# A change to a kernel

A Trainium2 kernel in raw Bass. Each change is traced through the code before it is run; then its result is given, and at the end why.

## The inputs

From the reference program:

~~~python
kernel_name = 'mk_seq_preln_d1_jaxref_r8_1d0f19'
_drawn_inputs = setup_inputs
def setup_inputs(seed: int=0):
    np.random.seed(seed)
    _w = jnp.asarray
    def _L0_attn_setup():
        import jax, jax.numpy as jnp
        import numpy as np
        B, T, D, H = (2, 256, 128, 16)
        DH = D // H
        ROPE_BASE = 10000.0
        def _rope(Xh, cos, sin):
            x0 = Xh[..., 0::2]
            x1 = Xh[..., 1::2]
            r0 = cos * x0 - sin * x1
            r1 = sin * x0 + cos * x1
            return jnp.stack((r0, r1), axis=-1).reshape(Xh.shape)
        key = jax.random.key(seed)
        ks = jax.random.split(key, 5)
        s = 1.0 / np.sqrt(D)
        return {'X': jax.random.normal(ks[0], (B, T, D), dtype=jnp.float32), 'W_q': jax.random.normal(ks[1], (D, D), dtype=jnp.float32) * s, 'W_k': jax.random.normal(ks[2], (D, D), dtype=jnp.float32) * s, 'W_v': jax.random.normal(ks[3], (D, D), dtype=jnp.float32) * s, 'W_o': jax.random.normal(ks[4], (D, D), dtype=jnp.float32) * s}
    _L0_attn_in = _L0_attn_setup()
    def _L0_ffn_setup():
        import jax, jax.numpy as jnp
        import numpy as np
        DIM = 128
        HIDDEN = 384
        SCALE = 1.0 / 127.0
        def _dequant(w_int, dtype):
            return w_int.astype(dtype) * jnp.asarray(SCALE, dtype)
        key = jax.random.key(seed)
        k_x, k_g, k_u, k_d = jax.random.split(key, 4)
        x = jax.random.normal(k_x, (4, 256, DIM), dtype=jnp.float32)
        w_gate = jax.random.randint(k_g, (HIDDEN, DIM), -127, 128, dtype=jnp.int32)
        w_up = jax.random.randint(k_u, (HIDDEN, DIM), -127, 128, dtype=jnp.int32)
        w_down = jax.random.randint(k_d, (DIM, HIDDEN), -127, 128, dtype=jnp.int32)
        return {'x': x, 'w_gate': w_gate, 'w_up': w_up, 'w_down': w_down}
    _L0_ffn_in = _L0_ffn_setup()
    _d = {'L0_attn_X': _L0_attn_in['X'], 'L0_attn_W_q': _L0_attn_in['W_q'], 'L0_attn_W_k': _L0_attn_in['W_k'], 'L0_attn_W_v': _L0_attn_in['W_v'], 'L0_attn_W_o': _L0_attn_in['W_o'], 'L0_ffn_w_gate': _L0_ffn_in['w_gate'], 'L0_ffn_w_up': _L0_ffn_in['w_up'], 'L0_ffn_w_down': _L0_ffn_in['w_down']}
    _x0 = _d['L0_attn_X']
    _d['L0_attn_X'] = jax.random.normal(jax.random.fold_in(jax.random.key(seed), 1), (4, 512, 128), dtype=_x0.dtype)
    del _x0
    return _d
def setup_inputs(seed=0):
    import zlib
    import numpy as np
    out = dict(_drawn_inputs(seed))
    spreads = {}
    factors = {}
    for name, (base, spread) in spreads.items():
        noise = np.random.default_rng([zlib.crc32(name.encode()), seed]).standard_normal(out[name].shape)
        drawn = base * np.exp(spread * noise) if base else spread * noise
        out[name] = jnp.asarray(drawn.astype(out[name].dtype))
    for name, factor in factors.items():
        out[name] = (out[name] * factor).astype(out[name].dtype)
    return out
~~~

## The kernel

This version passes the check below. Parts that the changes do not touch are left out, as marked.

~~~python
from contextlib import ExitStack
import concourse.bass as bass
from concourse import mybir
B, T, D = 4, 512, 128
H, DH = 16, 8
P = 128
NB = T // P
HID = 384
NC = HID // P
UH = 4
G = H // UH
EPS = 1e-5
SCALE = float(DH) ** -0.5
W_SCALE = 1.0 / 127.0
MASKED = -1e30
RUNS = [(3, 0), (2, 1), (1, 2)]
TERMS = sum(n for n, _ in RUNS)
XR = TERMS * DH
MR = 3
HP = H // 2
GP = UH // 2
Q = 64
QB = T // Q
NAT = ([[(j, a, 1)] for j in range(7, 3, -1) for a in range(GP)] + [[(3, 0, GP)], [(2, 0, GP)],
       [(1, 0, GP), (0, 0, GP)]])
STS = ([[(a, QB - kb, 0)] * (kb > 0) + [(a, kb, Q * kb)] for a in range(GP) for kb in range(4)]
       + [[(0, 4, 0), (1, 4, T // 2)]])
NN, NS = len(NAT), len(STS)
def back(seq, k):
    return next(d for d in range(1, len(seq)) if seq[k - d] == seq[k])
NAT_BANKS, ST_BANKS = 3, 2
NAT_SEQ = [k % NAT_BANKS for k in range(G * NN)]
ST_SEQ = [k % ST_BANKS for k in range(G * NS)]
PLACE = {(a, kb): (n, c) for n, pieces in enumerate(STS) for a, kb, c in pieces}
SLOT = [0, 1, 2, 1]
WARM = [14, 8]
POS = 11
HB, HT = NB // 2, T // 2
SQ = T // 32
PROJ_BANK = [1, 0, 1, 0]
ST_AT = 7
ST_STEP = (0, 1, 3, 4, 5, 6, 7, 9, 10)
PV_ORDER = (0, 1, 2, 3, 7, 6, 5, 4)
PV_AT = (10, 10, 10, 10, 10, 10, 10, 10)
MAX_AT = 1
M_AT = (10, 10, 10, 10)
def turned_at(p):
    for i in range(NS):
        if ST_AT + ST_STEP[i] in (p, p + POS):
            return (ST_AT + ST_STEP[i]) // POS, i
    return None
LATE = [i for i in range(NS) if ST_AT + ST_STEP[i] >= POS]
PE_AT = {"q": (0, 0), "q_swap": (0, 3), "k": (0, 4), "k_swap": (0, 7), "w_o": (1, 4), "xn2_T": (2, 2), "gate0":
         (2, 4), "up0": (2, 5), "gate1": (2, 7), "up1": (2, 8), "gate2": (2, 10), "up2": (3, 2), "down0": (3,
         5), "down1": (3, 7), "down2": (3, 7), "down3": (3, 7), "xn_T": 4, "v": 7}
DVE_AT = {"q": (0, 0), "q_swap": (0, 3), "k": (0, 6), "turn1": (0, 10), "k_swap": (0, 8), "norm1": (1, 0),
# ... lines 57 to 59 left out
POOL_ORDER = [["causal0", "q_sum", "causal1", "q_rest", "causal2", "q_last", "k_sum", "k_rest"],
# ... lines 61 to 63 left out
STAGES = ["sum", "rest", "last"]
ACT_AT = {"max": 1, "q0": (0, 7), "q1": (0, 8), "values": (1, 0), "k0": (0, 9), "k1": (1, 4), "xn2_T": (2, 2),
          "tanh0": (2, 5), "tanh1": (2, 7), "tanh2": (2, 10), "xn_T": 5, "v": 10}
def layer_kernel(nc, X_d, w_proj_d, w_ffn_d, ident_d, const_d, out_d):
    PROJ_TURN = sorted(range(4), key=lambda n: PE_AT[("q", "q_swap", "k", "k_swap")[n]])
    F32, BF16, I32 = mybir.dt.float32, mybir.dt.bfloat16, mybir.dt.int32
    ALU, ACT, AX = mybir.AluOpType, mybir.ActivationFunctionType, mybir.AxisListType
    x_v = X_d.rearrange("b (i p) d -> b p i d", p=P)
    out_v = out_d.rearrange("b (i p) d -> b p i d", p=P)
    q_scr = nc.dram_tensor("q_scr", [B, D, TERMS, T], BF16, kind="Internal").ap()
    k_scr = nc.dram_tensor("k_scr", [B, D, TERMS, T], BF16, kind="Internal").ap()
    ctx = ExitStack()
    with ctx:
        def sb(name, shape, dt=F32):
            return ctx.enter_context(nc.sbuf_tensor(name, shape, dt))
        def sem(name):
            return ctx.enter_context(nc.semaphore(name))
        def bank(name):
            return ctx.enter_context(nc.psum_tensor(name, [P, T], F32))
# ... lines 83 to 91 left out
        qx, kx = sb("qx", [P, HP, T], BF16), sb("kx", [P, HP, T], BF16)
        qs, ks = sb("qs", [P, 2 * GP, QB, 2, Q], BF16), sb("ks", [P, 2 * GP, QB, 2, Q], BF16)
        stats, mean_var = sb("stats", [P, B * NB, 6]), sb("mean_var", [P, B * NB, 2])
        rstd = sb("rstd", [P, B * NB])
# ... lines 96 to 101 left out
        v_nat = sb("v_nat", [P, B, QB, HP, DH])
        v_aug = sb("v_aug", [P, QB, HP, 32])
        pick = sb("pick", [P, 2, 3, 2, P], BF16)
        m_row = sb("m_row", [P, 2, UH * NB])
# ... lines 106 to 108 left out
        mT = sb("mT", [3 * UH * NB, P], BF16)
        pT = sb("pT", [P, 3, NS, T])
        o_tok, o_nat = sb("o_tok", [P, 2, SQ, 2, 2 * DH]), sb("o_nat", [P, SQ, 2, 2, DH])
        denom = sb("denom", [P, 2, SQ, 2])
        oT = sb("oT", [P, T])
        x2, xn2, xn2T = sb("x2", [P, NB, D]), sb("xn2", [P, NB, D]), sb("xn2T", [P, T])
        th, gated = sb("th", [P, T]), sb("gated", [P, T])
        hT = sb("hT", [P, NC, T])
        nat_b = [bank(f"nat{n}") for n in range(NAT_BANKS)]
        st_b = [bank(f"st{n}") for n in range(ST_BANKS)]
        o_b = bank("o")
        m_b = [bank("misc0"), bank("misc1")]
        wo_b, x2t_b = (st_b[0], st_b[1]), (nat_b[2], o_b)
        gu_b = [(m_b[1], m_b[0], nat_b[0]), (nat_b[1], st_b[0], st_b[1])]
        down_b = x2t_b
        L = B - 1
        pick_b = [(o_b, m_b[1]), (st_b[0], st_b[1])]
        x0_in, x_in, w_in, wi_in = sem("x0_in"), sem("x_in"), sem("w_in"), sem("wi_in")
        c_in, id_in = sem("c_in"), sem("id_in")
        ones_in, scr_q, scr_k = sem("ones_in"), sem("scr_q"), sem("scr_k")
        q_in, k_in = [sem("q_in0"), sem("q_in1")], [sem("k_in0"), sem("k_in1")]
        qs_in, ks_in = [sem("qs_in0"), sem("qs_in1")], [sem("ks_in0"), sem("ks_in1")]
        m_in = [sem("m_in0"), sem("m_in1")]
        stored = sem("stored")
        nat_done, st_done, pv_done, mt_done = sem("nat_done"), sem("st_done"), sem("pv_done"), sem("mt_done")
        xt_done, proj_done = sem("xt_done"), sem("proj_done")
        v_done = sem("v_done")
        wo_done, x2t_done, gu_done, down_done = sem("wo_done"), sem("x2t_done"), sem("gu_done"), sem("down_done")
        picked = sem("picked")
        max_done, rot_done, const_done = sem("max_done"), sem("rot_done"), sem("const_done")
        ln1, ln2, xn_done, xn2_done = sem("ln1"), sem("ln2"), sem("xn_done"), sem("xn2_done")
        ot_done, denom_done, onat_done, oT_done = sem("ot_done"), sem("denom_done"), sem("onat_done"), sem("oT_done")
        x2_done = sem("x2_done")
        gated_done, h_done, y_done = sem("gated_done"), sem("h_done"), sem("y_done")
# ... lines 143 to 146 left out
        qs_clear = sem("qs_clear")
        clear_done, mp, mask_done = sem("clear_done"), sem("mp"), sem("mask_done")
        split = [sem("split_q"), sem("split_k")]
        va_done, rs1_done, rs2_done = sem("va_done"), sem("rs1_done"), sem("rs2_done")
        MASKS = 6
        CLEARED = 11
        MP, SPLIT = 4, 5
        def loads(b, g):
            return 2 * b + (0, 1, 1, 2)[g]
        block = ctx.enter_context(nc.Block())
        @block.tensor
        def _(pe):
            def nat_step(u, g, i):
                out = nat_b[NAT_SEQ[g * NN + i]]
                ago = back(NAT_SEQ, g * NN + i)
                if not (isinstance(u, int) and u * NN + i < ago):
# ... lines 163 to 168 left out
                for m, (j, a0, n) in enumerate(NAT[i]):
                    pe.matmul(o3[m][:, :, Q * j:Q * j + Q], ident16[:, :],
                              mask16[:, :].unsqueeze(1).broadcast_to([P, n, Q]) if n > 1 else mask16[:, :].unsqueeze(1),
                              start=(m == 0), stop=False, skip_group_check=True)
                for m, (j, a0, n) in enumerate(NAT[i]):
                    for a in range(n):
                        mm = pe.matmul(o3[m][:, a, :],
                                       qs[:, GP * (g % 2) + a0 + a, j, :, :].rearrange("p s r -> p (s r)"),
                                       kx[:, GP * g + a0 + a, 0:Q * j + Q],
                                       start=False, stop=True, skip_group_check=True)
                mm.then_inc(nat_done, 1)
            def st_step(u, b, g, i):
                if i == 0:
                    first = isinstance(b, int) and b == 0
                    if first and g == 0:
                        pe.wait_ge(act_in, 9)
                        pe.wait_ge(ones_in, 32)
                    else:
                        pe.wait_ge(ks_in[g % 2], 32 * loads(b, g))
                    pe.wait_ge(m_in[g % 2], 32 * (G // 2 * b + g // 2 + 1))
                ago = back(ST_SEQ, g * NS + i)
                if not (isinstance(u, int) and u * NS + i < ago):
                    pe.wait_ge(exp_done, u * NS + i + 1 - ago)
                for a, kb, c in STS[i]:
                    mm = pe.matmul(st_b[ST_SEQ[g * NS + i]][:, c:c + T - Q * kb],
                                   ks[:, GP * (g % 2) + a, kb, :, :].rearrange("p s r -> p (s r)"),
                                   qx[:, GP * g + a, Q * kb:T], start=True, stop=True)
                mm.then_inc(st_done, 1)
            def pv_step(b, t, kb):
                need = 6 if kb == 4 else 4
                pe.wait_ge(mask_done, MASKS * (G * b + 2 * t + 1) + need)
                if kb == 0 and t == 0:
                    pe.wait_ge(va_done, b + 1)
                if kb == 0 and not (isinstance(b, int) and b == 0 and t == 0):
                    pe.wait_ge(ot_done, 2 * b + t)
                for a in range(2 * GP):
                    n, c = PLACE[a % GP, kb]
                    mm = pe.matmul(o_b[32 * a:32 * a + 32, Q * kb:T], v_aug[:, kb, 2 * GP * t + a, :],
                                   pT[:, SLOT[2 * t + a // GP], n, c:c + T - Q * kb],
                                   start=(kb == 0), stop=(kb == PV_ORDER[-1]), skip_group_check=True)
                if kb == PV_ORDER[-1]:
                    mm.then_inc(pv_done, 1)
            def max_T(u):
                n = MP * (u + 1) if isinstance(u, int) else pe.to_reg(MP * (u + 1))
                pe.wait_ge(const_done, 1)
                pe.wait_ge(mp, n)
                pe.transpose(m_b[0][:, 0:P // 2].bitcast(BF16), m_pad[:, :], ident16[:, :]).then_inc(mt_done, 1)
            def four_T(out, src, done):
                for i in range(NB):
                    mm = pe.transpose(out[:, P * i:P * i + P], src(i), ident[:, :])
                mm.then_inc(done, 1)
            def xn_T(b):
                pe.wait_ge(xn_done, b + 1)
                if b:
                    pe.wait_ge(xtc_done, b)
                four_T(m_b[1], lambda i: xn[:, NB * b + i, :], xt_done)
            def project(b, n):
                pe.matmul(m_b[PROJ_BANK[n]][:, :], w_proj[:, n, :], xnT[:, b, :], start=True,
                          stop=True).then_inc(proj_done, 1)
            def values(b):
                if b:
                    pe.wait_ge(vc_done, b)
                for kb in range(QB):
                    for s in range(2):
                        mm = pe.matmul(m_b[0][Q * s:Q * s + Q, Q * kb:Q * kb + Q], xnT[:, b, Q * kb:Q * kb + Q],
                                       w_proj[:, 4, Q * s:Q * s + Q], start=True, stop=True)
                mm.then_inc(v_done, 1)
            def w_o(b):
                pe.wait_ge(oT_done, b + 1)
                for i in range(NB):
                    mm = pe.matmul(m_b[0][:, P * i:P * i + P], oT[:, P * i:P * i + P], w_proj[:, 5, :],
                                   start=True, stop=True)
                mm.then_inc(wo_done, 1)
            def xn2_T(b):
                pe.wait_ge(xn2_done, 2 * b + 2)
                four_T(m_b[1], lambda i: xn2[:, i, :], x2t_done)
            def gate_up(b, c, n):
                pe.matmul(m_b[n][:, :], w_ffn[:, n, P * c:P * c + P], xn2T[:, :],
                          start=True, stop=True).then_inc(gu_done, 1)
            def down(b, i):
                if i == 0:
                    pe.wait_ge(h_done, NC * b + NC)
                for c in range(NC):
                    mm = pe.matmul(m_b[1][:, P * i:P * i + P], hT[:, c, P * i:P * i + P],
                                   w_ffn[:, 2, P * c:P * c + P], start=(c == 0), stop=(c == NC - 1))
                if i == NB - 1:
                    mm.then_inc(down_done, 1)
            def body(b, first, last):
                for g in range(G):
                    u = b * G + g
                    for p in range(POS):
# ... lines 260 to 341 left out
                        for n, kb in enumerate(PV_ORDER):
                            if POS * (g % 2) + p == PV_AT[n] and not (first and g < 2):
                                pv_step(b if g > 1 else b - 1, 0 if g > 1 else 1, kb)
            def keep_warm(n, out):
                for i in range(WARM[n]):
                    pe.matmul(out[:, :], minus[:, 0:P], minus[:, :], start=True, stop=True)
# ... lines 348 to 363 left out
            for w, n in ((0, 0), (1, 0), (0, 1), (0, 2), (1, 1), (1, 2)):
                pe.wait_ge(split[w], min(2 * n + 2, SPLIT))
                for pair in range(2):
                    mm = pe.matmul(pick_b[w][pair][:, :], pick[:, w, n, pair, :], parts[:, w, n, :],
                                   start=(n == 0), stop=(n == 2), skip_group_check=True)
                if n == 2:
                    mm.then_inc(picked, 1)
            pe.wait_ge(const_done, 2)
            pe.wait_ge(act_in, 3)
            for i in range(NN):
                if i == 1:
                    pe.wait_ge(dve_in, 3)
                nat_step(0, 0, i)
                if i == 8:
                    pe.wait_ge(act_in, 5)
                    xn_T(1)
            pe.wait_ge(xtc_done, 2)
            pe.wait_ge(vc_done, 1)
            values(1)
            body(0, True, False)
            for b in range(1, B - 1):
                body(b, False, False)
            body(B - 1, False, True)
            for i in LATE:
                st_step(B * G - 1, L, G - 1, i)
            for kb in PV_ORDER:
                pv_step(L, 1, kb)
            def turn_half(out, src, half, done):
                for i in range(HB):
                    mm = pe.transpose(out[:, P * i:P * i + P], src(HB * half + i), ident[:, :])
                mm.then_inc(done, 1)
            for half in range(2):
                pe.wait_ge(oT_done, L + half + 1)
                for i in range(HB):
                    k = P * (HB * half + i)
                    mm = pe.matmul(wo_b[half][:, P * i:P * i + P], oT[:, k:k + P], w_proj[:, 5, :],
                                   start=True, stop=True)
                mm.then_inc(wo_done, 1)
            keep_warm(1, down_b[0])
            for half in range(2):
                if half == 0:
                    pe.wait_ge(xn2_done, 2 * L + 1)
                    turn_half(x2t_b[0], lambda i: xn2[:, i, :], 0, x2t_done)
                pe.wait_ge(x2tc_done, L + half + 1)
                for c in range(NC):
                    if half == 0 and c == NC - 1:
                        pe.wait_ge(xn2_done, 2 * L + 2)
                        turn_half(x2t_b[1], lambda i: xn2[:, i, :], 1, x2t_done)
                    for n in range(2):
                        pe.matmul(gu_b[half][c][:, HT * n:HT * n + HT], w_ffn[:, n, P * c:P * c + P],
                                  xn2T[:, HT * half:HT * half + HT], start=True, stop=True).then_inc(gu_done, 1)
            for half in range(2):
                pe.wait_ge(h_done, NC * (L + half + 1))
                for i in range(HB):
                    k = P * (HB * half + i)
                    for c in range(NC):
                        mm = pe.matmul(down_b[half][:, P * i:P * i + P], hT[:, c, k:k + P],
                                       w_ffn[:, 2, P * c:P * c + P], start=(c == 0), stop=(c == NC - 1))
                mm.then_inc(down_done, 1)
        @block.vector
        def _(dve):
            def row_max(u, g, i):
                dve.wait_ge(nat_done, u * NN + i + 1)
                c = 0
                for j, a0, n in NAT[i]:
                    w = Q * (j + 1)
                    last = dve.reduce_max(m_row[:, g % 2, QB * a0 + j:QB * (a0 + n - 1) + j + 1:QB],
                                          nat_b[NAT_SEQ[g * NN + i]][:, c:c + n * w].rearrange("p (a k) -> p a k", a=n),
                                          AX.X)
                    c += n * w
                last.then_inc(max_done, 1)
            def split_max(u, g, step):
# ... lines 436 to 450 left out
                op.then_inc(mp, 1)
            def spread(src, st, step, tiles=NB):
                for i in range(tiles):
                    last = dve.bn_stats(st(i), src(i))
                if step is not None:
                    last.then_inc(step, 1)
            def means(n, st, mv, step, tiles=NB):
                n = n if isinstance(n, int) else dve.to_reg(n)
                dve.wait_ge(x0_in, 16)
                dve.wait_ge(step, n)
                for i in range(tiles):
                    last = dve.bn_aggr(mv(i), st(i))
                last.then_inc(step, 1)
            def centre(dst, src, mv, rs, done, tiles=NB):
                for i in range(tiles):
                    last = dve.tensor_scalar(dst(i), src(i), mv(i)[:, 0:1], rs(i), ALU.subtract, ALU.mult)
                last.then_inc(done, 1)
            def spread1(i0, tiles, turn):
                spread(lambda i: x_sb[:, i0 + i, :], lambda i: stats[:, i0 + i, :], ln1, tiles)
            def means1(i0, tiles, turn):
                means(2 * turn + 1, lambda i: stats[:, i0 + i, :], lambda i: mean_var[:, i0 + i, :], ln1, tiles)
            def centre1():
                dve.wait_ge(rs1_done, 2)
                centre(lambda i: xn[:, i, :], lambda i: x_sb[:, i, :],
                       lambda i: mean_var[:, i, :], lambda i: rstd[:, i:i + 1], xn_done)
            def spread2(b):
                dve.wait_ge(x2_done, b + 1)
                spread(lambda i: x2[:, i, :], lambda i: stats2[:, i, :], ln2)
            def means2(b):
                means(2 * b + 1, lambda i: stats2[:, i, :], lambda i: mean_var2[:, i, :], ln2)
            def centre2(b, half):
                dve.wait_ge(rs2_done, 2 * b + 2)
                k = NB // 2 * half
                centre(lambda i: xn2[:, k + i, :], lambda i: x2[:, k + i, :], lambda i: mean_var2[:, k + i, :],
                       lambda i: rstd2[:, k + i:k + i + 1], xn2_done, NB // 2)
            def rotate(b, n):
                turn = n if isinstance(b, int) and b == 0 else PROJ_TURN.index(n)
                dve.wait_ge(proj_done, 4 * b + turn + 1)
                if n % 2 == 0 and not (isinstance(b, int) and b == 0):
                    dve.wait_ge(split[n // 2], SPLIT * (b - 1) + 1)
                dve.tensor_tensor(rot[:, n, :], m_b[PROJ_BANK[n]][:, :], cos if n % 2 == 0 else sin,
                                  ALU.mult).then_inc(rot_done, 1)
            def squares(t, k):
                return o_tok[:, t, k, :, :].rearrange("p k s e -> p (k s e)")
            def turn(t, k):
                dve.transpose(squares(t, k), o_b[:, 32 * k.start:32 * k.stop]).then_inc(ot_done, 1)
            def invert(t, k, n):
                dve.wait_ge(ot_done, n)
                dve.reciprocal(denom[:, t, k, :], o_tok[:, t, k, :, DH]).then_inc(denom_done, 1)
            def divide(t, k, n):
                dve.wait_ge(denom_done, n)
                dve.tensor_tensor(o_nat[:, k, t, :, :], o_tok[:, t, k, :, 0:DH],
                                  denom[:, t, k, :].unsqueeze(3).broadcast_to([P, k.stop - k.start, 2, DH]),
                                  ALU.mult).then_inc(onat_done, 1)
            def turn_back(k, n):
                dve.wait_ge(onat_done, n)
                dve.transpose(oT[:, 32 * k.start:32 * k.stop],
                              o_nat[:, k, :, :, :].rearrange("p k t s e -> p (k t s e)")).then_inc(oT_done, 1)
            ALL = slice(0, SQ)
            def turn_pair(b, t):
                dve.wait_ge(pv_done, 2 * b + t + 1)
                turn(t, ALL)
            def normalise(b, t):
                invert(t, ALL, 2 * b + t + 1)
                divide(t, ALL, 2 * b + t + 1)
            def add_x(b):
                dve.wait_ge(wo_done, b + 1)
                xs = x_sb[:, :, :].rearrange("p (b n) d -> p b (n d)", b=B)
                dve.tensor_tensor(x2[:, :, :].rearrange("p i d -> p (i d)"), m_b[0][:, :], xs[:, b, :],
                                  ALU.add).then_inc(x2_done, 1)
            def hidden_gate(b, c):
                dve.wait_ge(tanh_done, NC * b + c + 1)
                if c:
                    dve.wait_ge(h_done, NC * b + c)
                dve.scalar_tensor_tensor(gated[:, :], th[:, :], 1.0, m_b[0][:, :], ALU.add,
                                         ALU.mult).then_inc(gated_done, 1)
            def hidden_up(b, c):
                dve.wait_ge(gated_done, NC * b + c + 1)
                dve.wait_ge(gu_done, 2 * (NC * b + c) + 2)
                dve.scalar_tensor_tensor(hT[:, c, :], gated[:, :], 0.5, m_b[1][:, :], ALU.mult,
                                         ALU.mult).then_inc(h_done, 1)
            def add_y(b):
                dve.wait_ge(down_done, b + 1)
                x2f = x2[:, :, :].rearrange("p i d -> p (i d)")
                dve.tensor_tensor(x2f, m_b[1][:, :], x2f, ALU.add).then_inc(y_done, 1)
            def body(b, first, last):
                for g in range(G):
                    u = b * G + g
                    for p in range(POS):
                        if not (last and g == G - 1):
                            row_max(u + 1, (g + 1) % G, p)
                        for step in range(MP):
                            if M_AT[step] == p and p < POS and not (last and g == G - 1):
                                split_max(u + 1, (g + 1) % G, step)
                            if M_AT[step] == p + POS:
                                split_max(u, g, step)
                        if first and g == 0 and p == 8:
                            spread1(2 * NB, 2 * NB, 2)
                        if first and g == 0 and p == 9:
                            means1(2 * NB, 2 * NB, 2)
                        if first and g == 1 and p == 10:
                            dve.wait_ge(wi_in, 16)
                            dve.tensor_scalar(w_ffn[:, :, :], w_int[:, :, :], W_SCALE, None,
                                              ALU.mult).then_inc(const_done, 1)
                        for n, name in enumerate(("q", "q_swap", "k", "k_swap")):
                            if not last and (g, p) == DVE_AT[name]:
                                rotate(b + 1, n)
                        if not first:
                            if (g, p) == DVE_AT["turn1"]:
                                turn_pair(b - 1, 1)
                            if (g, p) == DVE_AT["norm1"]:
                                normalise(b - 1, 1)
                            if (g, p) == DVE_AT["back"]:
                                turn_back(ALL, 2 * b)
                            if (g, p) == DVE_AT["add_x"]:
                                add_x(b - 1)
                            if (g, p) == DVE_AT["spread"]:
                                spread2(b - 1)
                            if (g, p) == DVE_AT["means"]:
                                means2(b - 1)
                            for half in range(2):
                                if (g, p) == DVE_AT[f"centre{half}"]:
                                    centre2(b - 1, half)
                        for c in range(NC):
                            if not first:
                                if (g, p) == DVE_AT[f"gate{c}"]:
                                    hidden_gate(b - 1, c)
                                if (g, p) == DVE_AT[f"up{c}"]:
                                    hidden_up(b - 1, c)
                        if (g, p) == DVE_AT["turn0"]:
                            turn_pair(b, 0)
                        if (g, p) == DVE_AT["add_y"] and not first:
                            add_y(b - 1)
                        if (g, p) == DVE_AT["norm0"]:
                            normalise(b, 0)
            def rotated():
                dve.wait_ge(rot_done, 4)
                dve.tensor_tensor(rest[:, 1, :], rot[:, 2, :], rot[:, 3, :], ALU.add).then_inc(split[1], 1)
            def left(n):
                dve.wait_ge(split[1], 2 * n + 2)
                dve.tensor_tensor(parts[:, 1, 2, :] if n else rest[:, 1, :], rest[:, 1, :], parts[:, 1, n, :],
                                  ALU.subtract).then_inc(split[1], 1)
# ... lines 593 to 600 left out
            dve.wait_ge(x_in, 16)
            spread(lambda i: x_sb[:, NB + i, :], lambda i: stats[:, NB + i, :], None, HB)
            left(0)
            spread(lambda i: x_sb[:, NB + HB + i, :], lambda i: stats[:, NB + HB + i, :], ln1, HB)
            left(1)
            means1(NB, NB, 1)
            def blocks_of(w, a, s):
                return pick_b[w][a][Q * s:Q * s + XR, :].rearrange("p (j r) -> p j r", j=QB)
# ... lines 609 to 614 left out
            for i in range(NN):
                row_max(0, 0, i)
            for step in range(MP):
                if M_AT[step] < POS:
                    split_max(0, 0, step)
            body(0, True, False)
            for b in range(1, B - 1):
                body(b, False, False)
            body(B - 1, False, True)
            def half_of(t, half):
                return t[:, HT * half:HT * half + HT]
            def blocks(half):
                return slice(HB * half, HB * half + HB)
            early, late = slice(0, SQ // 2), slice(SQ // 2, SQ)
            n = 2 * L + 2
            dve.wait_ge(pv_done, 2 * B)
            turn(1, early)
            turn(1, late)
            invert(1, early, n)
            invert(1, late, n + 1)
            divide(1, early, n)
            divide(1, late, n + 1)
            turn_back(early, n)
            turn_back(late, n + 1)
            dve.wait_ge(stored, 16 * L)
            for half in range(2):
                k = HB * half
                dve.wait_ge(wo_done, L + half + 1)
                dve.tensor_tensor(x2[:, blocks(half), :].rearrange("p i d -> p (i d)"), wo_b[half][:, 0:HT],
                                  x_sb[:, NB * L + k:NB * L + k + HB, :].rearrange("p i d -> p (i d)"),
                                  ALU.add).then_inc(x2_done, 1)
                dve.wait_ge(x2_done, L + half + 1)
                spread(lambda i: x2[:, k + i, :], lambda i: stats2[:, k + i, :], ln2, HB)
                means(2 * (L + half) + 1, lambda i: stats2[:, k + i, :], lambda i: mean_var2[:, k + i, :], ln2, HB)
            for half in range(2):
                dve.wait_ge(rs2_done, 2 * (L + half) + 2)
                k = HB * half
                centre(lambda i: xn2[:, k + i, :], lambda i: x2[:, k + i, :], lambda i: mean_var2[:, k + i, :],
                       lambda i: rstd2[:, k + i:k + i + 1], xn2_done, HB)
            for half in range(2):
                for c in range(NC):
                    n = NC * (L + half) + c + 1
                    th_h, gu = half_of(rot[:, c, :], half), gu_b[half][c]
                    dve.wait_ge(tanh_done, n)
                    dve.scalar_tensor_tensor(th_h, th_h, 1.0, gu[:, 0:HT], ALU.add,
                                             ALU.mult).then_inc(gated_done, 1)
                    dve.wait_ge(gated_done, n)
                    dve.scalar_tensor_tensor(half_of(hT[:, c, :], half), th_h, 0.5, gu[:, HT:T], ALU.mult,
                                             ALU.mult).then_inc(h_done, 1)
            for half in range(2):
                dve.wait_ge(down_done, L + half + 1)
                y = x2[:, blocks(half), :].rearrange("p i d -> p (i d)")
                dve.tensor_tensor(y, down_b[half][:, 0:HT], y, ALU.add).then_inc(y_done, 1)
        @block.scalar
        def _(act):
            def exp_step(u, b, g, i):
                act.wait_ge(st_done, u * NS + i + 1)
                b0 = isinstance(b, int) and b == 0
                if i == 0 and not (b0 and g < 3):
                    act.wait_ge(pv_done, 2 * b + (-1, 0, 0, 1)[g])
                if i == 0 and b0 and g == 2:
                    act.wait_ge(const_done, 3)
                act.activation(pT[:, SLOT[g], i, :], st_b[ST_SEQ[g * NS + i]][:, :], ACT.Exp,
                               scale=SCALE).then_inc(exp_done, 1)
            def copy_out(dst, src, wait, n, done):
                act.wait_ge(wait, n)
                act.activation(dst, src, ACT.Copy).then_inc(done, 1)
            def max_rows(u, b, g):
                if not (isinstance(u, int) and u == 0):
                    act.wait_ge(m_in[(g - 1) % 2], 32 * (G // 2 * b + (g + 1) // 2))
                copy_out(mT[:, :], m_b[0][0:3 * UH * NB, 0:P // 2].bitcast(BF16), mt_done, u + 1, mtc_done)
            def xn_T(b):
                copy_out(xnT[:, b, :], m_b[1][:, :], xt_done, b + 1, xtc_done)
            def v_copy(b):
                copy_out(v_nat[:, b, :, :, :].rearrange("p k h e -> p (k h e)"), m_b[0][:, :], v_done, b + 1, vc_done)
            def cast(b, w, n):
                done = split[w]
                act.wait_ge(done, SPLIT * b + 2 * n + 1)
                if n == 0 and not (isinstance(b, int) and b == 0):
                    act.wait_ge((scr_q, scr_k)[w], 16 * len(RUNS) * (b + 1))
                act.activation(parts[:, w, n, :], rest[:, w, :], ACT.Copy).then_inc(done, 1)
            def lay_values(b, first):
                act.wait_ge(vc_done, 1 if first else B)
                if first:
                    act.wait_ge(clear_done, CLEARED)
                else:
                    act.wait_ge(pv_done, 2 * b)
                va = v_aug[:, :, :, :].rearrange("p k h e -> p (k h) e")
                vn = v_nat[:, :, :, :, :].rearrange("p b k h e -> p b (k h) e")
                for s in range(2):
                    rows = slice(Q * s, Q * s + Q)
                    last = act.activation(va[rows, :, 16 * s:16 * s + DH], vn[rows, b, :, :], ACT.Copy)
                last.then_inc(va_done, 1)
            def xn2_T(b):
                copy_out(xn2T[:, :], m_b[1][:, :], x2t_done, b + 1, x2tc_done)
            def tanh(b, c):
                act.wait_ge(gu_done, 2 * (NC * b + c) + 1)
                act.activation(th[:, :], m_b[0][:, :], ACT.Tanh, scale=0.5).then_inc(tanh_done, 1)
            def body(b, first, last):
                for g in range(G):
                    u = b * G + g
                    for p in range(POS):
                        if p == ACT_AT["max"]:
                            max_rows(u, b, g)
                        if (g, p) == ACT_AT["values"]:
                            lay_values(b, first)
                        for n in range(2):
                            if not last and (g, p) == ACT_AT[f"q{n}"]:
                                cast(b + 1, 0, n)
                            if not last and (g, p) == ACT_AT[f"k{n}"]:
                                cast(b + 1, 1, n)
                        if not first and (g, p) == ACT_AT["xn2_T"]:
                            xn2_T(b - 1)
                        for c in range(NC):
                            if not first and (g, p) == ACT_AT[f"tanh{c}"]:
                                tanh(b - 1, c)
                        if g >= 2 and first and p == ACT_AT["xn_T"]:
                            xn_T(g)
                        if g >= 2 and first and p == ACT_AT["v"]:
                            v_copy(g)
                        if turned_at(p):
                            back_, i = turned_at(p)
                            if not back_:
                                exp_step(u, b, g, i)
                            elif not (first and g == 0):
                                exp_step(u - 1, b, (g - 1) % G, i)
# ... lines 741 to 753 left out
            def moving(w, a):
                act.activation((qx, kx)[w][:, a, :], pick_b[w][a][:, :], ACT.Copy).then_inc(act_in, 1)
            def stationary(w, a, s):
                act.activation((qs, ks)[w][Q * s:Q * s + XR, a, :, s, :],
                               pick_b[w][a][Q * s:Q * s + XR, :].rearrange("p (j r) -> p j r", j=QB),
                               ACT.Copy).then_inc(act_in, 1)
# ... lines 760 to 788 left out
            def half_of(t, half):
                return t[:, HT * half:HT * half + HT]
# ... lines 791 to 800 left out
        def _(pool):
            def wait(signal, n):
                if not isinstance(n, int):
                    n = pool.to_reg(n)
                    pool.wait_ge(clear_done, 1)
                pool.wait_ge(signal, n)
            def causal(u, g, n):
# ... lines 808 to 814 left out
                for s in range(2):
                    for v in views:
                        rows = v[Q * s:Q * s + Q]
                        last = pool.affine_select(out=rows, in_=rows, compare_op=ALU.is_ge, fill=0.0, base=0,
                                                  pattern=[[0, v.shape[1]], [1, Q]], channel_multiplier=-1)
                    last.then_inc(mask_done, 1)
                    wait(mask_done, MASKS * u + 2 * n + s + 1)
            def split_rot(b, w, stage):
                q, p3, done, n = rest[:, w, :], parts[:, w], split[w], SPLIT * b
                if stage == 0:
                    wait(rot_done, 4 * b + 2 * w + 2)
                    if not (isinstance(b, int) and b == 0):
                        wait(done, n)
                    pool.tensor_tensor(q, rot[:, 2 * w, :], rot[:, 2 * w + 1, :], ALU.add).then_inc(done, 1)
                if stage == 1:
                    wait(done, n + 2)
                    pool.tensor_tensor(q, q, p3[:, 0, :], ALU.subtract).then_inc(done, 1)
                if stage == 2:
                    wait(done, n + 4)
                    pool.tensor_tensor(p3[:, 2, :], q, p3[:, 1, :], ALU.subtract).then_inc(done, 1)
            def root(n, mv, rs, step, done):
                wait(step, n + 2)
                pool.tensor_scalar(rs, mv, EPS, None, ALU.add).then_inc(done, 1)
                wait(done, n + 1)
                pool.tensor_tensor(rs, rs, power[:, 0:rs.shape[1]], ALU.pow).then_inc(done, 1)
            def root2(b):
                root(2 * b, mean_var2[:, :, 1], rstd2[:, :], ln2, rs2_done)
            def centre1(b):
                wait(rs1_done, min(2 * b + 2, 6))
                for i in range(NB * b, NB * b + NB):
                    last = pool.tensor_scalar(xn[:, i, :], x_sb[:, i, :], mean_var[:, i, 0:1], rstd[:, i:i + 1],
                                              ALU.subtract, ALU.mult)
                last.then_inc(xn_done, 1)
            def body(b, first, last):
                for g in range(G):
                    u = b * G + g
                    if first and g == 1:
                        root(4, mean_var[:, 2 * NB:B * NB, 1], rstd[:, 2 * NB:B * NB], ln1, rs1_done)
                        centre1(2)
                    if first and g == 2:
                        centre1(3)
                    for job in POOL_ORDER[g]:
                        if job == "root2" and not first:
                            root2(b - 1)
                        if job[2:] in STAGES and not last:
                            split_rot(b + 1, "qk".index(job[0]), STAGES.index(job[2:]))
                        if job.startswith("causal") and not (first and g == 0):
                            causal(u - 1, (g - 1) % G, int(job[-1]))
            def clear(t, value=0.0):
                pool.memset(t, value).then_inc(clear_done, 1)
# ... lines 865 to 898 left out
        def _(sp):
            def store_run(b, w, run, rows=slice(0, D)):
                n, part = RUNS[run]
                t = sum(m for m, _ in RUNS[:run])
                src = (parts[rows, w, part:part + 1, :].broadcast_to([rows.stop - rows.start, n, T]) if w
                       else parts[rows, w, 0:n, :])
                sp.dma_start((q_scr, k_scr)[w][b, rows, t:t + n, :], src).then_inc((scr_q, scr_k)[w], 16)
            def scratch(b, w):
                sp.wait_ge(split[w], SPLIT * (b + 1))
                for run in range(len(RUNS)):
                    store_run(b, w, run)
            def load(b, g, w):
                n = 16 * len(RUNS) * (1 if isinstance(b, int) and b == 0 and g == 1 else b + 2)
                sp.wait_ge((scr_q, scr_k)[w], n)
                h0 = UH * g
                for s in range(2):
                    sp.dma_start((qx, kx)[w][Q * s:Q * s + XR, GP * g:GP * g + GP, :],
                                 (q_scr, k_scr)[w][b, DH * h0:DH * (h0 + UH)].rearrange(
                                     "(h s i) t c -> s (i t) h c", s=2, i=DH)[s]
                                 ).then_inc((q_in, k_in)[w][g % 2], 16)
            def spread(u, b, g, w):
                if w and not (isinstance(u, int) and u < 2):
                    sp.wait_ge(st_done, NS * (u - 1))
                else:
                    sp.wait_ge((q_in, k_in)[w][g % 2], 32 * loads(b, g))
                for s in range(2):
                    rows = slice(Q * s, Q * s + XR)
                    sp.dma_start((qs, ks)[w][rows, GP * (g % 2):GP * (g % 2) + GP, :, s, :].rearrange(
                                     "p h j r -> p (h j) r"),
                                 (qx, kx)[w][rows, GP * g:GP * g + GP, :].rearrange("p h (j r) -> p (h j) r", r=Q)
                                 ).then_inc((qs_in, ks_in)[w][g % 2], 16)
            def max_rows(u, g):
                sp.wait_ge(mtc_done, u + 1)
                for s in range(2):
                    sp.dma_start(qx[Q * s + XR:Q * s + XR + MR, GP * g:GP * g + GP, :],
                                 mT[:, Q * s:Q * s + Q]).then_inc(m_in[g % 2], 16)
            def store(b):
                sp.wait_ge(y_done, b + 1)
                sp.dma_start(out_v[b], x2[:, :, :]).then_inc(stored, 16)
                n = 16 * (b + 1) if isinstance(b, int) else sp.to_reg(16 * (b + 1))
                sp.wait_ge(c_in, 16)
                sp.wait_ge(stored, n)
            def body(b, first, last):
                for g in range(G):
                    u = b * G + g
                    if g == 1 and not last:
                        scratch(b + 1, 0)
                    if g == 2 and not last:
                        scratch(b + 1, 1)
                    max_rows(u, g)
                    if first and g == 0:
                        load(0, 2, 0)
                        load(0, 2, 1)
                        spread(1, 0, 1, 1)
                    if g < 2:
                        spread(u + 2, b, g + 2, 0)
                    elif not last:
                        spread(u + 2, b + 1, g - 2, 0)
                    if g == 2 and not last:
                        load(b + 1, 0, 1)
                    if not (first and g == 0) and not (last and g == 3):
                        spread(u + 1, b if g < 3 else b + 1, (g + 1) % G, 1)
                    if g == 0:
                        load(b, 3, 0)
                        load(b, 3, 1)
                    elif not last:
                        load(b + 1, g - 1, 0)
                        if g > 1:
                            load(b + 1, g - 1, 1)
                    if g == 3 and not first:
                        store(b - 1)
# ... lines 970 to 977 left out
            for s in range(2):
                sp.dma_start(ks[Q * s + XR:Q * s + XR + MR, :, :, s, :].rearrange("p h j r -> p (h j) r"),
                             minus[0:6 * GP, :]).then_inc(ones_in, 16)
            for t in range(2):
                rows = slice(32 + 32 * t, 64 + 64 * t)
# ... lines 983 to 1001 left out
            for half in range(2):
                k = slice(HB * half, HB * half + HB)
                sp.wait_ge(y_done, L + half + 1)
                sp.dma_start(out_v[L, :, k, :], x2[:, k, :]).then_inc(stored, 16)
            sp.wait_ge(stored, 16 * (L + 2))
def kernel(**inputs):
    import numpy as np
# ... lines 1009 to 1011 left out
    def turned(name, order=None):
        w = np.asarray(inputs[name])
        return np.ascontiguousarray((w if order is None else w[order]).T)
# ... lines 1015 to 1026 left out
    arrays = {
# ... lines 1028 to 1031 left out
        "const": np.concatenate([cos, sin, np.tile(np.triu(np.full((Q, Q), MASKED, np.float32), 1), (2, 1))], axis=1),
    }
    nc = bacc.Bacc("TRN2", target_bir_lowering=False, num_devices=1)
    args = [nc.dram_tensor(f"in_{n}", a.shape, mb.dt.from_np(a.dtype), kind="ExternalInput").ap()
            for n, a in arrays.items()]
    args.append(nc.dram_tensor("out_0", (B, T, D), mb.dt.float32, kind="ExternalOutput").ap())
# ... lines 1038 to 1041 left out
~~~

## The check

Each version is built for the chip and then run in the instruction-level simulator with its race detector on. The run must end, and the outputs must be finite and agree with the reference within bounds. A version can fail by a data race, a semaphore race, a deadlock, NaN or inf, wrong values, a read of memory that it has not written, or a refusal by the build. The simulator fills memory that was never written with NaN and refuses most reads of bytes that still belong to an earlier tile.

## Change 1, to the kernel above

~~~diff
--- before.py
+++ after.py
@@ -121,6 +121,7 @@
         wo_b, x2t_b = (st_b[0], st_b[1]), (nat_b[2], o_b)
         gu_b = [(m_b[1], m_b[0], nat_b[0]), (nat_b[1], st_b[0], st_b[1])]
         down_b = x2t_b
+        late_b = nat_b[0]
         L = B - 1
         pick_b = [(o_b, m_b[1]), (st_b[0], st_b[1])]
         x0_in, x_in, w_in, wi_in = sem("x0_in"), sem("x_in"), sem("w_in"), sem("wi_in")
@@ -207,6 +208,22 @@
                                    pT[:, SLOT[2 * t + a // GP], n, c:c + T - Q * kb],
                                    start=(kb == 0), stop=(kb == PV_ORDER[-1]), skip_group_check=True)
                 if kb == PV_ORDER[-1]:
+                    mm.then_inc(pv_done, 1)
+            def pv_half(half, kb):
+                done = MASKS * (G * L + G - 1)
+                if kb == 0:
+                    pe.wait_ge(mask_done, done + 4)
+                    pe.wait_ge(ot_done, 2 * L + 1)
+                if kb == 4:
+                    pe.wait_ge(mask_done, done + 6)
+                lo, hi = max(Q * kb, HT * half), HT * half + HT
+                for a in range(2 * GP):
+                    n, c = PLACE[a % GP, kb]
+                    c += lo - Q * kb
+                    mm = pe.matmul((o_b, late_b)[half][32 * a:32 * a + 32, lo:hi], v_aug[:, kb, 2 * GP + a, :],
+                                   pT[:, SLOT[2 + a // GP], n, c:c + hi - lo],
+                                   start=(kb == 0), stop=(kb == (3, PV_ORDER[-1])[half]), skip_group_check=True)
+                if kb == (3, PV_ORDER[-1])[half]:
                     mm.then_inc(pv_done, 1)
             def max_T(u):
                 n = MP * (u + 1) if isinstance(u, int) else pe.to_reg(MP * (u + 1))
@@ -386,8 +403,10 @@
             body(B - 1, False, True)
             for i in LATE:
                 st_step(B * G - 1, L, G - 1, i)
-            for kb in PV_ORDER:
-                pv_step(L, 1, kb)
+            for half in range(2):
+                for kb in PV_ORDER:
+                    if Q * kb < HT * (half + 1):
+                        pv_half(half, kb)
             def turn_half(out, src, half, done):
                 for i in range(HB):
                     mm = pe.transpose(out[:, P * i:P * i + P], src(HB * half + i), ident[:, :])
@@ -399,7 +418,8 @@
                     mm = pe.matmul(wo_b[half][:, P * i:P * i + P], oT[:, k:k + P], w_proj[:, 5, :],
                                    start=True, stop=True)
                 mm.then_inc(wo_done, 1)
-            keep_warm(1, down_b[0])
+                if half == 0:
+                    keep_warm(1, down_b[0])
             for half in range(2):
                 if half == 0:
                     pe.wait_ge(xn2_done, 2 * L + 1)
@@ -492,8 +512,8 @@
                                   ALU.mult).then_inc(rot_done, 1)
             def squares(t, k):
                 return o_tok[:, t, k, :, :].rearrange("p k s e -> p (k s e)")
-            def turn(t, k):
-                dve.transpose(squares(t, k), o_b[:, 32 * k.start:32 * k.stop]).then_inc(ot_done, 1)
+            def turn(t, k, src=o_b):
+                dve.transpose(squares(t, k), src[:, 32 * k.start:32 * k.stop]).then_inc(ot_done, 1)
             def invert(t, k, n):
                 dve.wait_ge(ot_done, n)
                 dve.reciprocal(denom[:, t, k, :], o_tok[:, t, k, :, DH]).then_inc(denom_done, 1)
@@ -627,17 +647,7 @@
                 return slice(HB * half, HB * half + HB)
             early, late = slice(0, SQ // 2), slice(SQ // 2, SQ)
             n = 2 * L + 2
-            dve.wait_ge(pv_done, 2 * B)
-            turn(1, early)
-            turn(1, late)
-            invert(1, early, n)
-            invert(1, late, n + 1)
-            divide(1, early, n)
-            divide(1, late, n + 1)
-            turn_back(early, n)
-            turn_back(late, n + 1)
-            dve.wait_ge(stored, 16 * L)
-            for half in range(2):
+            def add_half(half):
                 k = HB * half
                 dve.wait_ge(wo_done, L + half + 1)
                 dve.tensor_tensor(x2[:, blocks(half), :].rearrange("p i d -> p (i d)"), wo_b[half][:, 0:HT],
@@ -646,11 +656,26 @@
                 dve.wait_ge(x2_done, L + half + 1)
                 spread(lambda i: x2[:, k + i, :], lambda i: stats2[:, k + i, :], ln2, HB)
                 means(2 * (L + half) + 1, lambda i: stats2[:, k + i, :], lambda i: mean_var2[:, k + i, :], ln2, HB)
-            for half in range(2):
+            def centre_half(half):
+                k = HB * half
                 dve.wait_ge(rs2_done, 2 * (L + half) + 2)
-                k = HB * half
                 centre(lambda i: xn2[:, k + i, :], lambda i: x2[:, k + i, :], lambda i: mean_var2[:, k + i, :],
                        lambda i: rstd2[:, k + i:k + i + 1], xn2_done, HB)
+            dve.wait_ge(pv_done, 2 * L + 2)
+            turn(1, early)
+            invert(1, early, n)
+            divide(1, early, n)
+            turn_back(early, n)
+            dve.wait_ge(stored, 16 * L)
+            dve.wait_ge(pv_done, 2 * L + 3)
+            turn(1, late, late_b)
+            add_half(0)
+            invert(1, late, n + 1)
+            divide(1, late, n + 1)
+            turn_back(late, n + 1)
+            centre_half(0)
+            add_half(1)
+            centre_half(1)
             for half in range(2):
                 for c in range(NC):
                     n = NC * (L + half) + c + 1
~~~

### Trace

1. Hunks in order.
   - `late_b = nat_b[0]` gives a second name to a PSUM bank that is also `gu_b[0][2]`.
   - `pv_half(half, kb)` is new on TensorE. It reads `pT` and `v_aug`, writes `o_b` or `late_b`, waits on `mask_done` and `ot_done`, and increments `pv_done`.
   - The last `pv_step(L, 1, kb)` loop becomes two half loops.
   - `keep_warm(1, down_b[0])` moves between the two w_o halves.
   - `turn` gets `src=o_b`.
   - The VectorE tail is reordered, with waits `pv_done` 2L+2 and 2L+3. `add_half` and `centre_half` are the old loop bodies.

2. Constants: L=3, G=4, T=512, HT=256, Q=64, QB=8, NS=9, NN=11, MASKS=6, SQ=16. `PLACE` gives (a,0)->(4a,0), (a,1)->(4a+1,64), (a,7)->(4a+1,0), (a,2)->(4a+2,128), (a,6)->(4a+2,0), (a,3)->(4a+3,192), (a,5)->(4a+3,0), (0,4)->(8,0), (1,4)->(8,256).

3. Does `pv_half` cover the same products?
   - Half 0 takes kb 0,1,2,3, since 64*kb<256. For kb=1, lo=64, hi=256 and c=64, so `pT` columns 64:256 match queries 64:256. For kb=3, c=192 with width 64 gives 192:256.
   - Half 1 takes 0,1,2,3,7,6,5,4. For kb=0, c=256 gives 256:512. For kb=1, c=64+192=256. For kb=3, lo=256 and c=192+64=256, width 256. For kb=5, lo=320, c=0, width 192. For kb=7, lo=448, width 64, columns 0:64 of step 4a+1. For kb=4, c=0 or 256, width 256.
   - `SLOT[2 + a // GP]` and `2 * GP + a` equal the old expressions at t=1. Keys above 3 are causally absent from half 0. Widths of output and moving operand agree.

4. Accumulation. `start=(kb == 0)` comes first in each half and writes all 256 columns that are read later. The Trainium skill's PSUM page says a first matmul clears the bank's bits over the quadrants it writes, and the following ones add where the bit is set. The four values of a write partitions 32a..32a+31, four separate quadrants, so no group clears another's bits. Half 1 has its own bank. Its unwritten columns 0:256 matter only if they are read; `late` is slice(8,16), so `turn` reads columns 256:512 only.

5. Mask waits. The old values at b=3, t=1 were 6*(12+2+1)+4=94, and 96 for kb=4. The new `done` is 6*(12+3)=90, hence 94 and 96. Half 0 keeps 94 at kb=0. Half 1 reaches 96 at kb=4, the only key block placed in step 8. Dropping the repeated waits for other kb loses nothing, because the same queue has already passed 94. The body of `causal` is partly left out; the thresholds are the ones it served before.

6. Is `nat_b[0]` free when half 1 writes it? For u=15 bank 0 takes i=0,3,6,9 (33, 36, 39, 42 mod 3 are 0). Its reader is `row_max(15, ...)`, issued in VectorE's body at g=2 of the last batch, and no row_max(16) exists. `split_max` for u=15 is partly left out, but it ends in `op.then_inc(mp, 1)`, and `max_T` waits `mp` for MP*(u+1)=64 before the row-maximum rows that the late scores need. `row_max` itself increments `max_done` at its last reduction. `pe.wait_ge(ot_done, 2 * L + 1)` additionally places half 0 and half 1 after turn0 of batch 3. The bank has no reader left.

7. Is `o_b` free for half 0? Its previous content, batch 3 t=0, is read by the turn that raises `ot_done` to 7: two per batch for 0..2 gives 6, plus one. The wait value is 2*3+1=7.

8. `pv_done` count: 6 from batches 0..2, 7 from batch 3 t=0, 8 from half 0 (kb==3), 9 from half 1 (kb==4). VectorE waits 8 and then 9. `exp_step` asks at most 2*3+1=7, and `lay_values` at most 6. The increments come from one engine whose matmuls complete in program order by the TensorE page, so 8 cannot mean the second half.

9. Cross-engine bank use at the overlap: VectorE reads `o_b` in turn early while TensorE writes `nat_b[0]`. These are different banks, so the collision rule is not met. `turn(1, late, late_b)` comes after `pv_done` 9. A TensorE write into nat0 next occurs at gu_b[0][2], after `pe.wait_ge(xn2_done, 2 * L + 2)`=8, raised by `centre_half(1)`. That follows `invert(1, late, n + 1)`, which waits `ot_done` 9 and thus completion of the late turn. The alias closes.

10. VectorE chain counts. Early: `ot_done` 7->8 and invert waits 8; `denom_done` 7->8 and divide waits 8; `onat_done` 8 and turn_back waits 8; `oT_done` 3->4. Late: 9, 9, 9, then `oT_done` 5. Each same-engine dependent pair retains its wait. `turn_back(early)` needs o_nat for t=0 as well, produced at `onat_done` 7 and below its threshold.

11. Could the interleaving block?
   - TensorE: half 0, half 1, wait `oT_done` 4, w_o half 0 (`wo_done` 4), keep_warm, wait `oT_done` 5.
   - VectorE: after 8, turn_back early gives 4; waits `stored` 48, raised by `store(2)` in SP's last body, which needs `y_done` 3 from the VectorE body; waits `pv_done` 9, which needs no VectorE tail work; turn late; `add_half(0)` waits `wo_done` 4, available from `oT_done` 4; turn_back late gives 5.
   - No cycle so far.

12. `centre_half(0)` waits `rs2_done` 8 before `add_half(1)`. `root` waits ln2 n+2. `ln2` is 6 after three batches, spread makes 7, and means waits 7 and makes 8. The pool tail call is left out. The per-half VectorE thresholds 8 and 10 agree with two increments per root, the first at `ln2` 8, which needs only half 0. `add_half(1)` then goes 9, 10. The blocking risk stays with the hidden call alone.

13. Score banks under w_o. `wo_b[0]` is st0 and `wo_b[1]` is st1. `oT_done` 4 now descends only from mask 94, so is the last exp's read of st1 covered? TensorE itself passed mask 96 in `pv_half(1, 4)` before either w_o half, so this closes as before. w_o half 1 writes st1 while `add_half(0)` reads st0. gu_b[1] reuses both after `xn2_done` 8, after both adds.

14. SBUF overlap: w_o half 0 reads `oT` 0:256 while turn_back late writes 256:512, which is disjoint. `centre_half(0)` uses blocks 0:2 and `add_half(1)` uses 2:4 of x2, stats2 and mean_var2. Among the accesses to xn2, transposing half 0 overlaps only centre of half 1.

15. `keep_warm` writes nat2 eight times between the w_o halves. Its last reader was `row_max(15)`, already ordered in step 6; the next real writer is turn_half(x2t_b[0]) on the same engine with start-type output. `WARM[1]` is unchanged. Operands match earlier ones: fp32 PSUM into a VectorE transpose, 256 columns, output starts at 32a.

16. Weighing: no printed line yields a fault. The riskiest new access is the late half in `nat_b[0]`, closed on entry by `pe.wait_ge(ot_done, 2 * L + 1)` with the `mp` chain, and on reuse by `pe.wait_ge(xn2_done, 2 * L + 2)`. The residual risk is the hidden pool and ScalarE tails. The forecast is that the run should end with the right values.

Verdict before the run: it passes the check (chance of passing: 90 in 100).

### Result

The version passed the check. It also gave the right result on a Trainium2 chip.

## Why change 1 passed

A near version failed with a data race:

~~~text
PsumBankConflict: PSUM bank conflict (core 0): DVE READ(o) and the earlier PE WRITE(o) both use PSUM bank 5, partitions 0-31, and nothing orders them: the earlier instruction is PE instruction #1169 and engine DVE is only synchronized with PE instructions through #1160.
Prior Instruction I-1796 :  PE Matmult out=[dt.float32@o_set+256:[[512, 32], [1, 256]]] in=[dt.float32@pT_set+10496:[[13824, 128], [1, 256]], dt.float32@v_aug_set+640:[[2048, 128], [1, 32]]] start_tensor_calc=False stop_tensor_calc=False tile_size=(128, 32) tile_position=(0, 0) 
[cut]
~~~

From that version to this one:

~~~diff
--- before.py
+++ after.py
@@ -122,4 +122,5 @@
         gu_b = [(m_b[1], m_b[0], nat_b[0]), (nat_b[1], st_b[0], st_b[1])]
         down_b = x2t_b
+        late_b = nat_b[0]
         L = B - 1
         pick_b = [(o_b, m_b[1]), (st_b[0], st_b[1])]
@@ -220,5 +221,5 @@
                     n, c = PLACE[a % GP, kb]
                     c += lo - Q * kb
-                    mm = pe.matmul(o_b[32 * a:32 * a + 32, lo:hi], v_aug[:, kb, 2 * GP + a, :],
+                    mm = pe.matmul((o_b, late_b)[half][32 * a:32 * a + 32, lo:hi], v_aug[:, kb, 2 * GP + a, :],
                                    pT[:, SLOT[2 + a // GP], n, c:c + hi - lo],
                                    start=(kb == 0), stop=(kb == (3, PV_ORDER[-1])[half]), skip_group_check=True)
@@ -512,6 +513,6 @@
             def squares(t, k):
                 return o_tok[:, t, k, :, :].rearrange("p k s e -> p (k s e)")
-            def turn(t, k):
-                dve.transpose(squares(t, k), o_b[:, 32 * k.start:32 * k.stop]).then_inc(ot_done, 1)
+            def turn(t, k, src=o_b):
+                dve.transpose(squares(t, k), src[:, 32 * k.start:32 * k.stop]).then_inc(ot_done, 1)
             def invert(t, k, n):
                 dve.wait_ge(ot_done, n)
@@ -668,5 +669,5 @@
             dve.wait_ge(stored, 16 * L)
             dve.wait_ge(pv_done, 2 * L + 3)
-            turn(1, late)
+            turn(1, late, late_b)
             add_half(0)
             invert(1, late, n + 1)
~~~

The easiest place to break was the overlap the change creates. VectorE may start `turn(1, early)` on `o_b` once `pv_done` reaches 8, while TensorE is still issuing `pv_half(1, kb)`.

The line that keeps it right is `(o_b, late_b)[half]`, with `late_b = nat_b[0]`. The second half's products go to another bank, and `turn(1, late, late_b)` reads them there after `pv_done` 9.

The near version wrote both halves to `o_b`. Its message names a PE write at `o_set+256`, 256 columns, partitions 0-31. The operand offsets decode to half 1, kb=2, a=0: `pT` 10496 = 2*4608 + 2*512 + 256, and `v_aug` 640 = 2*256 + 4*32. That is the ninth matmul of half 1, so #1160 is the last of half 0, exactly what `pv_done` 8 covers. The DVE read is likely `turn(1, early)`, on columns 0:256.

The columns are disjoint, yet the message and the Trainium skill's PSUM page both apply the rule by bank and partition quadrant.

Reuse of nat0 is ordered too. Its last `row_max` precedes the `mp` chain, and `gu_b[0][2]` is written only after `xn2_done` 8, which follows the late turn.

The trace in hindsight. The forecast was right. Step 9 decided it: the early turn reads `o_b` while half 1 writes `nat_b[0]`; step 6 closed the entry to that bank. Steps 5, 6, 12 and 13 leaned on partly or wholly left-out lines (`causal`, `split_max`, the Pool tail, the last exps). The simulator pass settles those doubts for its race and deadlock checks, including the hidden `root` call of step 12. The chip run separately shows a right result there. The near version's chip behaviour is not run.

To carry over. When one PSUM accumulation is split so that a reader starts on the first half early, check that the second half's writes go to another bank or quadrant, not merely other columns, and that the borrowed bank's last reader and next writer are both ordered.
